# A change to a kernel

A Trainium2 kernel in Tile for eight cores. Each change is traced through the code before it is run; then its result is given, and at the end why.

## The inputs

From the reference program:

~~~python
kernel_name = 'mk_adj_resnorm_d2_adj_128_1c81bb'
~~~

The reference program's inputs, by name, type and shape, before any split over the cores:

~~~text
x: bfloat16 [2708, 128]
adj: bfloat16 [2708, 2708]
L0_gnn_msg_w: bfloat16 [128, 256]
L0_gnn_msg_b: bfloat16 [128]
L0_gnn_upd_w: bfloat16 [128, 256]
L0_gnn_upd_b: bfloat16 [128]
L0_gnn_ln_w: bfloat16 [128]
L0_gnn_ln_b: bfloat16 [128]
L1_gnn_Wq: bfloat16 [128, 128]
L1_gnn_bq: bfloat16 [128]
L1_gnn_Wk: bfloat16 [128, 128]
L1_gnn_bk: bfloat16 [128]
L1_gnn_Wv: bfloat16 [128, 128]
L1_gnn_bv: bfloat16 [128]
L1_gnn_Ws: bfloat16 [128, 128]
L1_gnn_bs: bfloat16 [128]
L1_gnn_Wb: bfloat16 [384, 1]
~~~

## The kernel

This version passes the check below. Parts that the changes do not touch are left out, as marked.

~~~python
import contextlib
import numpy as np
import ml_dtypes
import concourse.bass as bass
import concourse.tile as tile
from concourse import mybir
BF = mybir.dt.bfloat16
F32 = mybir.dt.float32
U16 = mybir.dt.uint16
I16 = mybir.dt.int16
I32 = mybir.dt.int32
U8 = mybir.dt.uint8
A = mybir.AluOpType
AX = mybir.AxisListType
ACT = mybir.ActivationFunctionType
N = 2708
D = 128
NC = 8
R = 339
P = 113
T = 3
LAST = N - R
DUP = 7 * R - LAST
COLS = NC * R
SEG = 170
NSEG = 16
K = 24
NE = 8
E = NE * 128
ECAP = 1020
LMAX = 60.0
H, C = 4, 32
def input_shard_spec():
    return {}
def kernel(tc, ins, outs):
# ... lines 36 to 67 left out
    with contextlib.ExitStack() as es:
# ... lines 69 to 73 left out
        def small():
            return ps_s.tile([128, 512], F32, name="ps_small")
        def big():
            return ps_b.tile([128, 512], F32, name="ps_big")
        def acc():
            return ps_a.tile([128, 512], F32, name="ps_acc")
        keyb = [cpool.tile([128, N], F32, name=f"key{t}") for t in range(2)]
        key = [keyb[t % 2][0:P] for t in range(T)]
        wide = cpool.tile([128, N], F32, name="wide")
        iotae = cpool.tile([P, E], I16, name="iotae")
        ones = cpool.tile([1, 128], BF, name="ones")
        pexp = cpool.tile([128, 1], F32, name="pexp")
        CH = [(0, 4 * SEG), (4 * SEG, 8 * SEG), (8 * SEG, N)]
        def key_cols(t, c0, c1):
            lo = key[t][:].bitcast(U16).rearrange("p (c two) -> p c two", two=2)[:, :, 0]
            nc.gpsimd.iota(lo[:, c0:c1], pattern=[[1, c1 - c0]], base=c0 + (DUP if c0 >= 7 * R else 0), channel_multiplier=0)
# ... lines 90 to 96 left out
        adjb = [cpool.tile([128, N], BF, name=f"adj{t}") for t in range(T)]
        adjt = [a[0:P] for a in adjb]
        cbf = cpool.tile([128, cw], BF, name="cbf")
        xall = cpool.tile([P, NC, T, D], BF, name="xall")
        xo = cpool.tile([P, T, D], BF, name="xo")
        own = cpool.tile([P, T], F32, name="own")
        wmu = cpool.tile([128, 2, 256], BF, name="wmu")
        eidx = cpool.tile([128, NE], F32, name="eidx")
        w1 = cpool.tile([128, 4, 128], BF, name="w1")
        brow = cpool.tile([1, 6, 128], BF, name="brow")
        bcol = cpool.tile([128, 3], BF, name="bcol")
        bc = cpool.tile([P, 5, 128], BF, name="bc")
# ... lines 109 to 138 left out
        trii1 = cv["trii"][:, P - 1:P]
        ident, headsel = cv["ident"], cv["headsel"]
        steps = []
        def at(when, fn, *args):
            steps.append((when, len(steps), fn, args))
        def emit():
            for _, _, fn, args in sorted(steps, key=lambda e: e[:2]):
                fn(*args)
            steps.clear()
        V, S, G, PE = nc.vector, nc.scalar, nc.gpsimd, nc.tensor
        def lnorm_stats(src, name):
            st = wk.tile([P, nc.vector.BN_STATS_DIM], F32, name=name + "_st")
            mv = wk.tile([P, nc.vector.BN_AGGR_DIM], F32, name=name + "_mv")
            rs = wk.tile([P, 1], F32, name=name + "_rs")
            nc.vector.bn_stats(out=st[:], in_=src)
            nc.vector.bn_aggr(out=mv[:], in_=st[:])
            nc.gpsimd.tensor_scalar(out=rs[:], in0=mv[:, 1:2], scalar1=1e-5, scalar2=None, op0=A.add)
            nc.gpsimd.tensor_tensor(out=rs[:], in0=rs[:], in1=pexp[0:P], op=A.pow)
            return mv, rs
        fj = cpool.tile([P, N], BF, name="fj")
        cneg = cpool.tile([128, 2], F32, name="cneg")
        nc.vector.memset(cneg[:, 1:2], -LMAX)
        x1T = cpool.tile([128, T, P], BF, name="x1T")
        lflag = cpool.tile([H, 1], BF, name="lflag")
        M = [cpool.tile([P, E], BF, name=f"M{t}") for t in range(T)]
        MT = [cpool.tile([128, NE, P], BF, name=f"MT{t}") for t in range(T)]
        MTa = [cpool.tile([128, NE, P], BF, name=f"MTa{t}") for t in range(T)]
        idxl = [cpool.tile([128, NE * 8], U16, name=f"idxl{t}") for t in range(T)]
        aii = [cpool.tile([P, 1], F32, name=f"aii{t}") for t in range(T)]
        dia = [cpool.tile([P, P], BF, name=f"dia{t}") for t in range(T)]
        W = 3 * K + 3
        tab = [cpool.tile([P, W], BF, name=f"tab{t}") for t in range(T)]
        rid = cpool.tile([P, 1], F32, name="rid")
# ... lines 172 to 174 left out
        cand = [cpool.tile([P, NSEG * 8], F32, name=f"cand{t}") for t in range(T)]
        deg = cpool.tile([P, T], F32, name="deg")
        ncap = cpool.tile([P, T], F32, name="ncap")
        sel = [cpool.tile([128, NE, 3], BF, name=f"sel{t}") for t in range(T)]
        selb = [cpool.tile([128, NE, W], BF, name=f"selb{t}") for t in range(T)]
        top = [cpool.tile([P, K], F32, name=f"top{t}") for t in range(T)]
        def halves(a, ty):
            return a[:].bitcast(ty).rearrange("p (k two) -> p k two", two=2)
        def key_copy(t, c0, c1, eng=S):
            (S.copy if eng is S else eng.tensor_copy)(out=halves(key[t], BF)[:, c0:c1, 1], in_=adjt[t][:, c0:c1])
        def seg_max(t, s):
            V.max(out=cand[t][:, 8 * s:8 * s + 8], in_=key[t][:, s * SEG:min(N, (s + 1) * SEG)])
        cnd = [cpool.tile([P, NSEG * 8], F32, name=f"cnd{t}") for t in range(T)]
        off = [cpool.tile([P, 2], F32, name=f"off{t}") for t in range(T)]
        dist = [cpool.tile([P, E], BF, name=f"dist{t}") for t in range(2)]
        po_t, kb_t, ohk_t, prod_t, rhs_t, pi_t, pq_t = {}, {}, {}, {}, {}, {}, {}
        def edge_chain(t, w):
            val = halves(top[t], BF)[:, :, 1]
            def c_cnd():
                V.scalar_tensor_tensor(out=cnd[t][:], in0=halves(cand[t], U16)[:, :, 0], scalar=own[:, t:t + 1], in1=cand[t][:], op0=A.not_equal, op1=A.mult)
            def c_max(k):
                V.max(out=top[t][:, 8 * k:8 * k + 8], in_=cnd[t][:])
            def c_rep(k):
                V.match_replace(out=cnd[t][:], in_to_replace=top[t][:, 8 * k:8 * k + 8], in_values=cnd[t][:], imm_value=0.0)
            def c_deg():
                vj = wk.tile([P, K], F32, name="vj")
                V.tensor_scalar(out=vj[:], in0=val, scalar1=0.0, scalar2=0.0, op0=A.is_gt, op1=A.add, accum_out=deg[:, t:t + 1])
            def c_pre():
                degb = wk.tile([P, 1], BF, name="degb")
                V.tensor_copy(out=degb[:], in_=deg[:, t:t + 1])
                po = po_t[t] = small()
                PE.matmul(po[0:P, 1:2], lhsT=cv["nsum"][0:P, 0:P], rhs=degb[:], start=True, stop=True)
                PE.matmul(po[0:P, 0:1], lhsT=cv["tri"][0:P, 0:P], rhs=degb[:], start=True, stop=True)
            def c_tab():
                b8 = top[t][:].bitcast(U8).rearrange("p (k four) -> p four k", four=4)
                G.tensor_copy(out=tab[t][:, 0:2 * K].rearrange("p (b k) -> p b k", b=2), in_=b8[:, 0:2, :])
                G.tensor_copy(out=tab[t][:, 2 * K:3 * K], in_=val)
            def c_off():
                V.tensor_copy(out=off[t][:], in_=po_t[t][0:P, 0:2])
            def c_off16():
                off16 = wk.tile([P, 1], U16, name="off16")
                V.tensor_copy(out=off16[:], in_=off[t][:, 0:1])
                V.tensor_copy(out=tab[t][:, 3 * K:3 * K + 2], in_=off16[:].bitcast(U8))
            def c_dist(h):
                S.activation(out=dist[t % 2][:, h * 512:(h + 1) * 512], in_=iotae[:, h * 512:(h + 1) * 512], func=ACT.Abs, bias=off[t][:, 1:2])
            def c_m(h):
                V.tensor_scalar(out=M[t][:, h * 512:(h + 1) * 512], in0=dist[t % 2][:, h * 512:(h + 1) * 512], scalar1=deg[:, t:t + 1], scalar2=None, op0=A.is_lt)
            def c_sel(h):
                pq = big()
                for i in range(4):
                    j = 4 * h + i
                    PE.matmul(pq[:, i * W:(i + 1) * W], lhsT=M[t][:, j * 128:(j + 1) * 128], rhs=tab[t][:], start=True, stop=True)
                S.copy(out=selb[t][:, 4 * h:4 * h + 4].rearrange("p a b -> p (a b)"), in_=pq[:, 0:4 * W])
            def c_kk():
                kk = kb_t[t, 0] = wk.tile([128, NE], F32, name="kk")
                V.scalar_tensor_tensor(out=kk[:], in0=selb[t][:, :, 3 * K + 1], scalar=-256.0, in1=eidx[:], op0=A.mult, op1=A.add)
            def c_kb():
                kb = kb_t[t] = wk.tile([128, NE], BF, name="kb")
                V.tensor_tensor(out=kb[:], in0=kb_t[t, 0][:], in1=selb[t][:, :, 3 * K], op=A.subtract)
            def c_ohk():
                ohk = ohk_t[t] = wk.tile([128, NE, K], BF, name="ohk")
                V.tensor_tensor(out=ohk[:], in0=cv["iotak"].unsqueeze(1).to_broadcast([128, NE, K]),
                                in1=kb_t[t][:].unsqueeze(2).to_broadcast([128, NE, K]), op=A.is_equal)
            def c_prod():
                prod = prod_t[t] = wk.tile([128, NE, 3, K], BF, name="prod")
                V.tensor_tensor(out=prod[:], in0=selb[t][:, :, 0:3 * K].rearrange("p i (b k) -> p i b k", b=3),
                                in1=ohk_t[t][:].unsqueeze(2).to_broadcast([128, NE, 3, K]), op=A.mult)
            def c_sum():
                with nc.allow_low_precision("one nonzero term a sum"):
                    V.tensor_reduce(out=sel[t][:], in_=prod_t[t][:], axis=AX.X, op=A.add)
            def c_rhs():
                rhs2 = rhs_t[t] = wk.tile([128, 2, NE, 8], BF, name="rhs2")
                V.tensor_tensor(out=rhs2[:], in0=sel[t][:, :, 0:2].rearrange("p i b -> p b i").unsqueeze(3).to_broadcast([128, 2, NE, 8]),
                                in1=cv["maskg2"].rearrange("p (b g) -> p b g", b=2).unsqueeze(2).to_broadcast([128, 2, NE, 8]), op=A.mult)
            def c_idx():
                pi = small()
                for b in range(2):
                    PE.matmul(pi[:, 0:NE * 8], lhsT=cv["r16"], rhs=rhs_t[t][:, b].rearrange("p a b -> p (a b)"), start=(b == 0), stop=(b == 1))
                V.tensor_copy(out=idxl[t][:], in_=pi[:, 0:NE * 8])
            at(w[0], c_cnd)
            for k in range(3):
# ... lines 256 to 276 left out
            at(w[2] + 2.7, lambda: G.indirect_copy(G0[t][:, 0:ECAP], dT[:], idxl[t][:], True))
        def mt_build(t, h):
            pt = big()[:].bitcast(BF)
            for i in range(4):
                PE.transpose(pt[:, i * 114:i * 114 + P], M[t][:, (4 * h + i) * 128:(4 * h + i + 1) * 128], ident[0:P, 0:P])
            S.copy(out=MT[t][:, 4 * h:4 * h + 4], in_=pt[:, 0:4 * 114].rearrange("k (s p) -> k s p", s=4)[:, :, 0:P])
        def mta_build(t, eng, h0, h1):
            eng.tensor_tensor(out=MTa[t][:, h0:h1], in0=MT[t][:, h0:h1], in1=sel[t][:, h0:h1, 2].unsqueeze(2).to_broadcast([128, h1 - h0, P]), op=A.mult)
        def diagonal(t):
            cdj = wk.tile([P, NSEG * 8], F32, name="cdj")
            V.scalar_tensor_tensor(out=cdj[:], in0=halves(cand[t], U16)[:, :, 0], scalar=own[:, t:t + 1], in1=halves(cand[t], BF)[:, :, 1],
                                   op0=A.is_equal, op1=A.mult, accum_out=aii[t][:])
            S.mul(out=dia[t][:], in_=ident[0:P, 0:P], mul=aii[t][:])
        NF = T * (4 + 3)
        fl = cpool.tile([P, NF + 2 * T], F32, name="fl")
        flb = cpool.tile([P, NF + 2 * T], BF, name="flb")
        fs = cpool.tile([1, 2], F32, name="fs")
        def negatives(t, i):
            S.activation(out=fj[:, 0:N // 4], in_=adjt[t][:, i * (N // 4):(i + 1) * (N // 4)], func=ACT.Relu, scale=-1.0, accum_out=fl[:, 4 * t + i:4 * t + i + 1])
        def row_flags(t):
            cval = halves(cand[t], BF)[:, :, 1]
            o = 4 * T + 3 * t
            S.activation(out=fj[:, 0:NSEG], in_=cval[:, 7::8], func=ACT.Sign, accum_out=fl[:, o:o + 1])
            S.activation(out=fj[:, 0:NSEG * 8], in_=cval, func=ACT.Sign, accum_out=fl[:, o + 1:o + 2])
            S.activation(out=fl[:, o + 2:o + 3], in_=off[t][:, 1:2], func=ACT.Relu, scale=-1.0, bias=ncap[:, t:t + 1])
            S.activation(out=fl[:, NF + t:NF + t + 1], in_=aii[t][:], func=ACT.Sign)
        def edge_caps():
            G.tensor_scalar(out=ncap[:], in0=deg[:], scalar1=-2.0 * ECAP, scalar2=None, op0=A.add)
        def core_flag():
            S.copy(out=fl[:, NF + T:NF + 2 * T], in_=deg[:])
            S.activation(out=flb[:, 0:4 * T], in_=fl[:, 0:4 * T], func=ACT.Sign)
            S.copy(out=flb[:, 4 * T:NF + 2 * T], in_=fl[:, 4 * T:NF + 2 * T])
            pf = small()
            PE.matmul(pf[0:1, 0:NF + 2 * T], lhsT=trii1[0:P], rhs=flb[:], start=True, stop=True)
            S.activation(out=fj[0:1, 0:2 * T], in_=pf[0:1, NF:NF + 2 * T], func=ACT.Copy, scale=-1.0, accum_out=fs[:, 0:1])
            S.activation(out=fj[0:1, 0:NF], in_=pf[0:1, 0:NF], func=ACT.Copy, accum_out=fs[:, 1:2])
            S.activation(out=yo[0:1, 0, D:D + 1], in_=fs[:, 1:2], func=ACT.Sign, bias=fs[:, 0:1])
        G0 = [cpool.tile([128, E], BF, name=f"G0_{t}") for t in range(T)]
        for t in range(T):
            nc.vector.memset(G0[t][:, ECAP:E], 0.0)
        aggT = cpool.tile([128, T, P], BF, name="aggT")
        x1 = cpool.tile([P, T, D], BF, name="x1")
        xb = cpool.tile([P, T, D], F32, name="xb")
        dT = cpool.tile([128, COLS], BF, name="dT")
        wT = cpool.tile([128, 4, 128], BF, name="wT")
        wvp = cpool.tile([128, 128], BF, name="wvp")
        bvp = cpool.tile([1, 128], BF, name="bvp")
        xoT = cpool.tile([128, R], BF, name="xoT")
        s_sb = cpool.tile([P, T, D], BF, name="s_sb")
        gd = cpool.tile([P, T, D], BF, name="gd")
        def weights(w):
            pw = small()[:].bitcast(BF)
            for i in range(2):
                PE.transpose(pw[:, i * 128:(i + 1) * 128], wmu[:, w, i * 128:(i + 1) * 128], ident)
            S.copy(out=wT[:, 2 * w:2 * w + 2].rearrange("p a b -> p (a b)"), in_=pw[:, 0:256])
        def own_xT():
            px = small()[:].bitcast(BF)
            for t in range(T):
                PE.transpose(px[:, t * 114:t * 114 + P], xo[:, t, :], ident[0:P, 0:P])
            S.copy(out=xoT[:].rearrange("k (t p) -> k t p", t=T), in_=px[:, 0:342].rearrange("k (t p) -> k t p", t=T)[:, :, 0:P])
        def own_s():
            psx = small()
            for t in range(T):
                o = psx[0:P, t * D:(t + 1) * D]
                PE.matmul(o, lhsT=xoT[:, t * P:(t + 1) * P], rhs=wT[:, 0], start=True, stop=False)
                PE.matmul(o, lhsT=ones[:, 0:P], rhs=brow[:, 0], start=False, stop=True)
            S.copy(out=s_sb[:].rearrange("p t d -> p (t d)"), in_=psx[0:P, 0:T * D])
        def own_d_msg():
            psd = small()
            for t in range(T):
                o = psd[0:P, t * D:(t + 1) * D]
                PE.matmul(o, lhsT=ident[0:P, 0:P], rhs=s_sb[:, t], start=True, stop=False)
                PE.matmul(o, lhsT=xoT[:, t * P:(t + 1) * P], rhs=wT[:, 1], start=False, stop=True)
            S.activation(out=gd[:].rearrange("p t d -> p (t d)"), in_=psd[0:P, 0:T * D], func=ACT.Gelu)
        xt_t = {}
        def d_xT(s):
            pt = big()[:].bitcast(BF)
            xt = xt_t[s] = wk.tile([128, 2 * T, P], BF, name="xt")
            for i in range(2 * T):
                PE.transpose(pt[:, i * 114:i * 114 + P], xall[:, s + i // T, i % T, :], ident[0:P, 0:P])
            S.copy(out=xt[:], in_=pt[:, 0:6 * 114].rearrange("k (s p) -> k s p", s=2 * T)[:, :, 0:P])
        def d_rows(s, h):
            pd = big()
            PE.matmul(pd[:, 0:R], lhsT=wT[:, 1], rhs=xt_t[s][:, h * T:(h + 1) * T], start=True, stop=True)
            S.copy(out=dT[:, (s + h) * R:(s + h + 1) * R].rearrange("k (p t) -> k t p", t=T),
                   in_=pd[:, 0:R].rearrange("k (t p) -> k t p", t=T))
        def w_prep():
            G.tensor_copy(out=wvp[:].rearrange("k (c h) -> k c h", h=H), in_=w1[:, 2].rearrange("k (h c) -> k c h", h=H))
            G.tensor_copy(out=bvp[:].rearrange("k (c h) -> k c h", h=H), in_=brow[:, 5].rearrange("k (h c) -> k c h", h=H))
        def x_bias():
            for t in range(T):
                G.tensor_tensor(out=xb[:, t], in0=xo[:, t], in1=bc[:, 1], op=A.add)
        pa_t, pm_t = {}, {}
        def l0_msg(t, h):
            msg = pm_t[t, h] = wk.tile([128, 4, D], BF, name=f"msg{h}")
            pm = big()
            for i in range(4):
                j = 4 * h + i
                o = pm[:, i * D:(i + 1) * D]
                PE.matmul(o, lhsT=M[t][:, j * 128:(j + 1) * 128], rhs=s_sb[:, t], start=True, stop=False)
                PE.matmul(o, lhsT=G0[t][:, j * 128:(j + 1) * 128], rhs=ident, start=False, stop=True)
            S.activation(out=msg[:].rearrange("p a b -> p (a b)"), in_=pm[:], func=ACT.Gelu)
        def l0_agg(t, h):
            if h == 0:
                pa_t[t] = acc()
            for i in range(4):
                PE.matmul(pa_t[t][:, 0:P], lhsT=pm_t[t, h][:, i], rhs=MTa[t][:, 4 * h + i], start=(h == 0 and i == 0), stop=False)
            if h == 1:
                PE.matmul(pa_t[t][:, 0:P], lhsT=gd[:, t], rhs=dia[t][:], start=False, stop=True)
                S.copy(out=aggT[:, t], in_=pa_t[t][:, 0:P])
        h_t = [cpool.tile([P, D], F32, name=f"h{t}") for t in range(T)]
        st_t = {}
        def u_gelu(t):
            pu = small()
            o = pu[0:P, 0:D]
            PE.matmul(o, lhsT=xoT[:, t * P:(t + 1) * P], rhs=wT[:, 2], start=True, stop=False)
            PE.matmul(o, lhsT=ones[:, 0:P], rhs=brow[:, 1], start=False, stop=False)
            PE.matmul(o, lhsT=aggT[:, t], rhs=wT[:, 3], start=False, stop=True)
            S.activation(out=h_t[t][:], in_=o, func=ACT.Gelu)
        def u_add(t):
            V.tensor_tensor(out=h_t[t][:], in0=h_t[t][:], in1=xo[:, t], op=A.add)
        def u_stats(t, n):
            st = st_t[t, n] = wk.tile([P, V.BN_STATS_DIM], F32, name=f"st{n}")
            V.bn_stats(out=st[:], in_=h_t[t][:])
        def u_aggr(t, n):
            mv = st_t[t, n, "mv"] = wk.tile([P, V.BN_AGGR_DIM], F32, name=f"mv{n}")
            V.bn_aggr(out=mv[:], in_=st_t[t, n][:])
        def u_rstd(t, n):
            rs = st_t[t, n, "rs"] = wk.tile([P, 1], F32, name=f"rs{n}")
            G.tensor_scalar(out=rs[:], in0=st_t[t, n, "mv"][:, 1:2], scalar1=1e-5, scalar2=None, op0=A.add)
            G.tensor_tensor(out=rs[:], in0=rs[:], in1=pexp[0:P], op=A.pow)
        def u_ln1a(t):
            V.scalar_tensor_tensor(out=h_t[t][:], in0=h_t[t][:], scalar=st_t[t, 0, "mv"][:, 0:1], in1=bc[:, 0], op0=A.subtract, op1=A.mult)
        def u_ln1b(t):
            V.scalar_tensor_tensor(out=h_t[t][:], in0=h_t[t][:], scalar=st_t[t, 0, "rs"][:], in1=xb[:, t], op0=A.mult, op1=A.add)
        def u_ln2(t):
            V.tensor_scalar(out=x1[:, t], in0=h_t[t][:], scalar1=st_t[t, 1, "mv"][:, 0:1], scalar2=st_t[t, 1, "rs"][:], op0=A.subtract, op1=A.mult)
        def u_out(t):
            pt = small()[:].bitcast(BF)
            PE.transpose(pt[:, 0:P], x1[:, t], ident[0:P, 0:P])
            V.tensor_copy(out=x1T[:, t], in_=pt[:, 0:P])
        def layer0(t, m0, m1, a0, a1, g, u, r1, r2):
            at(m0, l0_msg, t, 0)
            at(m1, l0_msg, t, 1)
            at(a0, l0_agg, t, 0)
            at(a1, l0_agg, t, 1)
            for when, fn_, a in ((g, u_gelu, ()), (u, u_add, ()), (u + .3, u_stats, (0,)), (u + .65, u_aggr, (0,)), (r1, u_rstd, (0,)), (u + .75, u_ln1a, ()),
                                 (r1 + .8, u_ln1b, ()), (r1 + 1.2, u_stats, (1,)), (r1 + 1.5, u_aggr, (1,)), (r2, u_rstd, (1,)), (r2 + .8, u_ln2, ()), (r2 + 1.2, u_out, ())):
                at(when, fn_, t, *a)
        xg = cpool.tile([128, T, NC, P], BF, name="xg")
        q = cpool.tile([P, T, D], BF, name="q")
        kvo = cpool.tile([P, T, 2 * D], BF, name="kvo")
        lii = cpool.tile([P, T, H], F32, name="lii")
        pvd = cpool.tile([P, T, D + H], BF, name="pvd")
        zb = cpool.tile([P, T], F32, name="zb")
        xrh = cpool.tile([P, T, D], F32, name="xrh")
        xs = cpool.tile([P, T, D], F32, name="xs")
        wa = cpool.tile([P, D], F32, name="wa")
        wb = cpool.tile([P, D], F32, name="wb")
        bcf = cpool.tile([128, 2], F32, name="bcf")
        kv = cpool.tile([128, COLS], F32, name="kv")
        kvb = kv[:].bitcast(BF).rearrange("k (s p t two) -> k s p t two", s=NC, t=T, two=2)
        yo = cpool.tile([P, T, D + 1], BF, name="yo")
        V.memset(yo[:, :, D:D + 1], 0.0)
        G1 = [cpool.tile([128, E], F32, name=f"G1_{t}") for t in range(T)]
        for t in range(T):
            nc.vector.memset(G1[t][:, ECAP:E], 0.0)
        nb = cpool.tile([128, 4], BF, name="nb")
        nn = cpool.tile([H, 4], F32, name="nn")
        ex = cpool.tile([H, 4], F32, name="ex")
        V.memset(ex[:, 0:2], 0.125)
        V.memset(ex[:, 2:4], 0.5)
        lab = [cpool.tile([128, D], F32, name=f"lab{i}") for i in range(2)]
        labb = [cpool.tile([128, D], BF, name=f"labb{i}") for i in range(2)]
        lna = cpool.tile([128, 2], F32, name="lna")
        def lb_gram():
            pw = small()
            for i in range(2):
                PE.matmul(pw[:, i * D:(i + 1) * D], lhsT=w1[:, i], rhs=w1[:, i], start=True, stop=True)
            for i in range(2):
                S.copy(out=lab[i][:], in_=pw[:, i * D:(i + 1) * D])
        def lb_mask():
            blk = headsel.unsqueeze(2).to_broadcast([128, H, C])
            for i in range(2):
                G.tensor_tensor(out=labb[i][:].rearrange("p (h c) -> p h c", h=H), in0=lab[i][:].rearrange("p (h c) -> p h c", h=H), in1=blk, op=A.mult)
                b = bcol[:, 2 - 2 * i:3 - 2 * i]
                G.tensor_tensor(out=nb[:, 2 + i:3 + i], in0=b, in1=b, op=A.mult)
        def lb_square():
            pw = small()
            for i in range(2):
                PE.matmul(pw[:, i * D:(i + 1) * D], lhsT=labb[i][:], rhs=labb[i][:], start=True, stop=True)
            for i in range(2):
                S.activation(out=lab[i][:], in_=pw[:, i * D:(i + 1) * D], func=ACT.Square, accum_out=lna[:, i:i + 1])
            S.copy(out=nb[:, 0:2], in_=lna[:])
        def lb_norm():
            pw = small()
            PE.matmul(pw[0:H, 0:4], lhsT=headsel, rhs=nb[:], start=True, stop=True)
            S.copy(out=nn[:], in_=pw[0:H, 0:4])
        def lb_bound():
            G.tensor_tensor(out=nn[:], in0=nn[:], in1=ex[:], op=A.pow)
            G.tensor_scalar(out=nn[:, 0:2], in0=nn[:, 0:2], scalar1=float(np.sqrt(D)), scalar2=None, op0=A.mult)
            G.tensor_tensor(out=nn[:, 0:2], in0=nn[:, 0:2], in1=nn[:, 2:4], op=A.add)
            G.tensor_tensor(out=nn[:, 0:1], in0=nn[:, 0:1], in1=nn[:, 1:2], op=A.mult)
        def lb_flag():
            S.activation(out=nn[:, 1:2], in_=nn[:, 0:1], func=ACT.Relu, bias=cneg[0:H, 1:2], scale=float(1.1 / np.sqrt(C)))
            S.activation(out=lflag[:], in_=nn[:, 1:2], func=ACT.Sign)
        ff = cpool.tile([1, 2], F32, name="ff")
        fi = cpool.tile([1, 1], I32, name="fi")
        def flag_count():
            pf = small()
            PE.matmul(pf[0:1, 0:NC], lhsT=trii1[0:P], rhs=yg[:, 0, :, D], start=True, stop=True)
            PE.matmul(pf[0:1, NC:NC + 1], lhsT=trii1[0:H], rhs=lflag[:], start=True, stop=True)
            S.activation(out=fj[0:1, 0:NC + 1], in_=pf[0:1, 0:NC + 1], func=ACT.Copy, accum_out=ff[:, 0:1])
            G.tensor_copy(out=fi[:], in_=ff[:, 0:1])
        def dense_path():
            sp = cpool
            blk = sp.tile([128, C, H], F32, name="sl_blk")
            nc.vector.tensor_copy(out=blk[:], in_=headsel.unsqueeze(1).to_broadcast([128, C, H]))
            mean = sp.tile([128, 128], F32, name="sl_mean")
            nc.vector.memset(mean[:], 1.0 / D)
            cols = sp.tile([128, 8], BF, name="sl_cols")
            for i, n in enumerate(["L0_gnn_msg_b", "L0_gnn_upd_b", "L0_gnn_ln_w", "L0_gnn_ln_b", "L1_gnn_bq", "L1_gnn_bk", "L1_gnn_bv", "L1_gnn_bs"]):
                nc.sync.dma_start(out=cols[:, i:i + 1], in_=ins[n][:].unsqueeze(1))
            wbc = sp.tile([128, 3], BF, name="sl_wbc")
            nc.sync.dma_start(out=wbc[:], in_=ins["L1_gnn_Wb"][:, :].rearrange("(a k) o -> k (a o)", a=3))
            cf = sp.tile([128, 8], F32, name="sl_cf")
            nc.vector.tensor_copy(out=cf[:], in_=cols[:])
            gw = sp.tile([128, 2], F32, name="sl_gw")
# ... lines 505 to 509 left out
            xc = sp.tile([128, 1], BF, name="sl_xc")
            cs = sp.tile([128, 16], F32, name="sl_cs")
            cb = sp.tile([128, 2], BF, name="sl_cb")
            qb = sp.tile([128, 128], BF, name="sl_qb")
            V = nc.vector
            nc.vector.tensor_copy(out=dn[:, 0:7 * R], in_=dT[:, 0:7 * R])
            nc.vector.tensor_copy(out=dn[:, 7 * R:N], in_=dT[:, 7 * R + DUP:COLS])
            def col_norm(dst, src, tmp):
                pn = small()
                nc.tensor.matmul(pn[:, 0:1], lhsT=mean[:], rhs=src, start=True, stop=True)
                V.tensor_tensor(out=tmp[:, 0:1], in0=src, in1=pn[:, 0:1], op=A.subtract)
                V.tensor_tensor(out=tmp[:, 1:2], in0=tmp[:, 0:1], in1=tmp[:, 0:1], op=A.mult)
                nc.tensor.matmul(pn[:, 1:2], lhsT=mean[:], rhs=tmp[:, 1:2], start=True, stop=True)
                V.tensor_scalar(out=tmp[:, 1:2], in0=pn[:, 1:2], scalar1=1e-5, scalar2=None, op0=A.add)
                nc.gpsimd.tensor_tensor(out=tmp[:, 1:2], in0=tmp[:, 1:2], in1=pexp[:], op=A.pow)
                V.tensor_tensor(out=dst, in0=tmp[:, 0:1], in1=tmp[:, 1:2], op=A.mult)
            with tc.For_i(0, N, 1) as i:
# ... lines 527 to 530 left out
                V.tensor_tensor(out=cs[:, 0:1], in0=pu[:, 0:1], in1=cf[:, 0:1], op=A.add)
                nc.scalar.activation(out=big_a[:], in_=dn[:], func=ACT.Gelu, bias=cs[:, 0:1])
                V.scalar_tensor_tensor(out=big_b[:], in0=big_a[:], scalar=1.0, in1=ab[:], op0=A.mult, op1=A.mult, accum_out=cs[:, 1:2])
                V.tensor_copy(out=cb[:, 0:1], in_=cs[:, 1:2])
                nc.tensor.matmul(pu[:, 1:2], lhsT=wT[:, 2], rhs=xc[:], start=True, stop=False)
                nc.tensor.matmul(pu[:, 1:2], lhsT=wT[:, 3], rhs=cb[:, 0:1], start=False, stop=True)
                nc.scalar.activation(out=cs[:, 2:3], in_=pu[:, 1:2], func=ACT.Gelu, bias=cf[:, 1:2])
                V.tensor_tensor(out=cs[:, 2:3], in0=cs[:, 2:3], in1=xc[:], op=A.add)
                col_norm(cs[:, 3:4], cs[:, 2:3], cs[:, 4:6])
# ... lines 540 to 542 left out
            for c0 in range(0, N, 512):
                c1 = min(N, c0 + 512)
                for j, (dst, w) in enumerate(((kT, w1[:, 1]), (vT, wvp[:]))):
                    pk = big()
                    nc.tensor.matmul(pk[:, 0:c1 - c0], lhsT=w, rhs=x1t[:, c0:c1], start=True, stop=True)
                    V.tensor_scalar(out=dst[:, c0:c1], in0=pk[:, 0:c1 - c0], scalar1=bcf[:, j:j + 1], scalar2=None, op0=A.add)
            with tc.For_i(0, N, 1) as i:
                nc.sync.dma_start(out=ab[:], in_=adj[bass.ds(i, 1), :].rearrange("o c -> (o c)").partition_broadcast(128))
# ... lines 551 to 555 left out
                V.tensor_tensor(out=cs[:, 1:2], in0=pu[:, 1:2], in1=cf[:, 7:8], op=A.add)
                V.tensor_scalar(out=qb[:], in0=blk[:].rearrange("p c h -> p (c h)"), scalar1=cs[:, 0:1], scalar2=None, op0=A.mult)
                V.tensor_scalar(out=big_b[:], in0=ab[:], scalar1=0.0, scalar2=-1e30, op0=A.is_equal, op1=A.mult)
                for c0 in range(0, N, 512):
                    c1 = min(N, c0 + 512)
                    pk = big()
                    nc.tensor.matmul(pk[:, 0:c1 - c0], lhsT=qb[:], rhs=kT[:, c0:c1], start=True, stop=True)
                    V.tensor_tensor(out=big_a[:, c0:c1], in0=pk[:, 0:c1 - c0], in1=big_b[:, c0:c1], op=A.add)
                V.tensor_reduce(out=cs[:, 2:3], in_=big_a[:], axis=AX.X, op=A.max)
                V.tensor_scalar(out=big_a[:], in0=big_a[:], scalar1=cs[:, 2:3], scalar2=None, op0=A.subtract)
                nc.scalar.activation(out=big_a[:], in_=big_a[:], func=ACT.Exp)
                V.scalar_tensor_tensor(out=big_b[:], in0=ab[:], scalar=0.0, in1=big_a[:], op0=A.not_equal, op1=A.mult, accum_out=cs[:, 3:4])
                V.scalar_tensor_tensor(out=big_a[:], in0=big_b[:], scalar=1.0, in1=vT[:], op0=A.mult, op1=A.mult, accum_out=cs[:, 4:5])
                V.tensor_scalar(out=cs[:, 3:4], in0=cs[:, 3:4], scalar1=1e-30, scalar2=None, op0=A.max)
                V.reciprocal(out=cs[:, 3:4], in_=cs[:, 3:4])
                V.tensor_tensor(out=cs[:, 4:5], in0=cs[:, 4:5], in1=cs[:, 3:4], op=A.mult)
                V.tensor_tensor(out=cs[:, 5:6], in0=cs[:, 4:5], in1=gw[:, 0:1], op=A.mult)
                V.scalar_tensor_tensor(out=cs[:, 5:6], in0=cs[:, 1:2], scalar=gw[:, 1:2], in1=cs[:, 5:6], op0=A.mult, op1=A.add)
                nc.tensor.matmul(pu[:, 2:3], lhsT=mean[:], rhs=cs[:, 5:6], start=True, stop=True)
                nc.scalar.activation(out=cs[:, 7:8], in_=pu[:, 2:3], func=ACT.Tanh, scale=0.5 * D)
                V.tensor_scalar(out=cs[:, 7:8], in0=cs[:, 7:8], scalar1=0.5, scalar2=0.5, op0=A.mult, op1=A.add)
                V.tensor_tensor(out=cs[:, 8:9], in0=cs[:, 1:2], in1=cs[:, 4:5], op=A.subtract)
# ... lines 578 to 580 left out
                nc.sync.dma_start(out=out[bass.ds(i, 1), :].rearrange("o c -> c o"), in_=cb[:, 1:2])
        def own_proj(t):
            pq = small()
            for i, (w, b) in enumerate(((w1[:, 0], brow[:, 2]), (w1[:, 1], brow[:, 4]), (wvp[:], bvp[:]), (w1[:, 3], brow[:, 3]))):
                o = pq[0:P, i * D:(i + 1) * D]
                PE.matmul(o, lhsT=x1T[:, t], rhs=w, start=True, stop=False)
                PE.matmul(o, lhsT=ones[:, 0:P], rhs=b, start=False, stop=True)
            S.mul(out=q[:, t], in_=pq[0:P, 0:D], mul=float(1.0 / np.sqrt(np.float32(C))))
            S.copy(out=kvo[:, t], in_=pq[0:P, D:3 * D])
            S.mul(out=xrh[:, t], in_=pq[0:P, 3 * D:4 * D], mul=0.5)
        def own_xs(t):
            G.tensor_tensor(out=xs[:, t], in0=xrh[:, t], in1=x1[:, t], op=A.add)
        def own_logit(t):
            lj = wk.tile([P, D], F32, name="lj")
            V.tensor_tensor(out=lj[:], in0=q[:, t], in1=kvo[:, t, 0:D], op=A.mult)
            pd = wk.tile([P, 1], F32, name="pd")
            V.tensor_scalar(out=pd[:], in0=aii[t][:], scalar1=0.0, scalar2=-1e4, op0=A.is_equal, op1=A.mult)
            V.tensor_reduce(out=lii[:, t], in_=lj[:].rearrange("p (h c) -> p h c", h=H), axis=AX.X, op=A.add)
            V.tensor_scalar(out=lii[:, t], in0=lii[:, t], scalar1=pd[:], scalar2=None, op0=A.add)
            S.activation(out=pvd[:, t, D:D + H], in_=lii[:, t], func=ACT.Exp)
        def own_pv(t):
            V.tensor_tensor(out=pvd[:, t, 0:D].rearrange("p (c h) -> p c h", h=H), in0=kvo[:, t, D:2 * D].rearrange("p (c h) -> p c h", h=H),
                            in1=pvd[:, t, D:D + H].unsqueeze(1).to_broadcast([P, C, H]), op=A.mult)
            zj = wk.tile([P, D], F32, name="zj")
            V.scalar_tensor_tensor(out=zj[:], in0=xrh[:, t], scalar=1.0, in1=wb[:], op0=A.mult, op1=A.mult, accum_out=zb[:, t:t + 1])
        def kv_table(t, h, split):
            s = slice(h * 4, (h + 1) * 4)
            for j, w in enumerate((w1[:, 1], wvp[:])):
                pk = big()
                PE.matmul(pk[:, 0:452], lhsT=w, rhs=xg[:, t, s], start=True, stop=True)
                o, i = kvb[:, s, :, t, j], pk[:, 0:452].rearrange("k (s p) -> k s p", s=4)
                if split and j:
                    V.tensor_scalar(out=o, in0=i, scalar1=bcf[:, j:j + 1], scalar2=None, op0=A.add)
                else:
                    S.activation(out=o, in_=i, func=ACT.Identity, bias=bcf[:, j:j + 1])
        def layer1_gather(t):
            G.indirect_copy(G1[t][:, 0:ECAP], kv[:], idxl[t][:], True)
        qe = [cpool.tile([128, E], BF, name=f"qe{t}") for t in range(T)]
        pr_t = [cpool.tile([128, E], BF, name=f"pr{t}") for t in range(2)]
        pvp_t = [cpool.tile([128, NE, D + H], BF, name=f"pvp{t}") for t in range(2)]
        pv_t, pl_t, o_t = {}, {}, {}
        den_t = [cpool.tile([P, H], F32, name=f"den{t}") for t in range(T)]
        ot_t = [cpool.tile([P, D], F32, name=f"ot{t}") for t in range(T)]
        df_t = [cpool.tile([P, D], F32, name=f"df{t}") for t in range(T)]
        o2_t = [cpool.tile([P, D], F32, name=f"o2{t}") for t in range(T)]
        z_t = cpool.tile([P, T], F32, name="z_t")
        def a_q(t, h):
            pq = big()
            PE.matmul(pq[:], lhsT=q[:, t], rhs=M[t][:, h * 512:(h + 1) * 512], start=True, stop=True)
            S.copy(out=qe[t][:, h * 512:(h + 1) * 512], in_=pq[:])
        def gcol(t):
            return G1[t][:].bitcast(BF).rearrange("p (c two) -> p c two", two=2)
        def a_prod(t, h):
            r = slice(h * 512, (h + 1) * 512)
            V.tensor_tensor(out=pr_t[t % 2][:, r], in0=qe[t][:, r], in1=gcol(t)[:, r, 0], op=A.mult)
        def a_v(t, h):
            pv = pv_t[t, h] = big()[:].bitcast(BF)
            for i in range(4):
                PE.transpose(pv[:, i * D:(i + 1) * D], gcol(t)[:, (4 * h + i) * 128:(4 * h + i + 1) * 128, 1], ident)
        def a_logit(t, h):
            pl = small()
            for i in range(4):
                j = 4 * h + i
                PE.matmul(pl[:, i * H:(i + 1) * H], lhsT=pr_t[t % 2][:, j * 128:(j + 1) * 128], rhs=headsel, start=True, stop=True)
            S.activation(out=pvp_t[t % 2][:, 4 * h:4 * h + 4, D:D + H], in_=pl[:, 0:4 * H].rearrange("p (a b) -> p a b", b=H), func=ACT.Exp)
        def a_pv(t, h):
            g = slice(4 * h, 4 * h + 4)
            pvp = pvp_t[t % 2]
            V.tensor_tensor(out=pvp[:, g, 0:D].rearrange("p a (c h) -> p a c h", h=H), in0=pv_t[t, h][:, 0:4 * D].rearrange("p (a c h) -> p a c h", a=4, h=H),
                            in1=pvp[:, g, D:D + H].unsqueeze(2).to_broadcast([128, 4, C, H]), op=A.mult)
        def a_own(t):
            po = o_t[t] = acc()
            PE.matmul(po[0:P, 0:D + H], lhsT=ident[0:P, 0:P], rhs=pvd[:, t], start=True, stop=False)
        def a_out(t, h):
            for i in range(4):
                j = 4 * h + i
                PE.matmul(o_t[t][0:P, 0:D + H], lhsT=MT[t][:, j], rhs=pvp_t[t % 2][:, j], start=False, stop=(j == NE - 1))
        def a_den(t):
            V.tensor_scalar(out=den_t[t][:], in0=o_t[t][0:P, D:D + H], scalar1=1e-30, scalar2=2.0, op0=A.max, op1=A.mult)
        def a_rec(t):
            V.reciprocal(out=den_t[t][:], in_=den_t[t][:])
        def a_div(t):
            V.tensor_tensor(out=ot_t[t][:].rearrange("p (c h) -> p c h", h=H), in0=o_t[t][0:P, 0:D].rearrange("p (c h) -> p c h", h=H),
                            in1=den_t[t][:].unsqueeze(1).to_broadcast([P, C, H]), op=A.mult)
        def a_gate(t):
            zj = wk.tile([P, D], F32, name="zj")
            V.scalar_tensor_tensor(out=zj[:], in0=ot_t[t][:], scalar=1.0, in1=wa[:], op0=A.mult, op1=A.mult, accum_out=z_t[:, t:t + 1])
            S.activation(out=z_t[:, t:t + 1], in_=z_t[:, t:t + 1], func=ACT.Tanh, bias=zb[:, t:t + 1])
        def a_diff(t):
            V.tensor_tensor(out=df_t[t][:], in0=xrh[:, t], in1=ot_t[t][:], op=A.subtract)
        def a_sum(t):
            V.tensor_tensor(out=o2_t[t][:], in0=xs[:, t], in1=ot_t[t][:], op=A.add)
        def a_mix(t):
            V.scalar_tensor_tensor(out=df_t[t][:], in0=df_t[t][:], scalar=z_t[:, t:t + 1], in1=o2_t[t][:], op0=A.mult, op1=A.add)
        def a_stats(t):
            st = st_t[t, 2] = wk.tile([P, V.BN_STATS_DIM], F32, name="st2")
            V.bn_stats(out=st[:], in_=df_t[t][:])
        def a_ln(t):
            V.tensor_scalar(out=yo[:, t, 0:D], in0=df_t[t][:], scalar1=st_t[t, 2, "mv"][:, 0:1], scalar2=st_t[t, 2, "rs"][:], op0=A.subtract, op1=A.mult)
        def layer1(t, w, r):
            for dt_, fn_, a in ((.05, a_prod, (0,)), (.1, a_v, (0,)), (.2, a_v, (1,)), (.1, a_prod, (1,)), (.6, a_logit, (0,)), (1.1, a_logit, (1,)),
                                (1.2, a_pv, (0,)), (1.3, a_own, ()), (1.4, a_out, (0,)), (1.6, a_pv, (1,)), (1.9, a_out, (1,)), (2.9, a_den, ()), (3.1, a_rec, ()),
                                (3.3, a_div, ()), (3.65, a_gate, ()), (3.8, a_diff, ()), (4.0, a_sum, ()), (4.3, a_mix, ()), (4.7, a_stats, ()), (5.05, u_aggr, (2,))):
                at(w + dt_, fn_, t, *a)
            at(r, u_rstd, t, 2)
            at(r + .9, a_ln, t)
            at(r + 1.3, send_out, t)
        def gates():
            G.tensor_tensor(out=wa[:], in0=bc[:, 2], in1=bc[:, 4], op=A.add)
            G.tensor_tensor(out=wb[:], in0=bc[:, 3], in1=bc[:, 4], op=A.subtract)
            G.tensor_copy(out=bcf[:], in_=bcol[:, 0:2])
        dum = cpool.tile([1, 1], F32, name="dum")
        V.memset(dum[:], 0.0)
        at(11.0, lambda: S.activation(out=dum[:], in_=dum[:], func=ACT.Gelu))
        at(12.0, weights, 0)
        at(12.3, weights, 1)
# ... lines 697 to 707 left out
        edge_chain(1, (25.9, 30.3, 33.0))
        edge_chain(2, (34.8, 39.1, 41.9))
        for w, fn_, a in ((16.8, d_xT, (0,)), (17.4, d_xT, (2,)), (18.0, d_rows, (0, 0)), (18.3, d_rows, (0, 1)), (18.7, d_xT, (4,)),
                          (19.3, d_rows, (2, 0)), (19.6, d_rows, (2, 1)), (20.0, d_xT, (6,)), (22.3, d_rows, (4, 0)), (23.3, d_rows, (4, 1)),
                          (23.7, d_rows, (6, 0)), (24.0, d_rows, (6, 1)), (24.6, own_xT, ()), (25.3, own_s, ()), (26.9, own_d_msg, ()),
                          (23.7, w_prep, ()), (24.5, x_bias, ()), (25.7, gates, ()),
                          (45.2, lb_gram, ()), (57.6, lb_mask, ()), (61.9, lb_square, ()), (62.5, lb_norm, ()), (74.6, lb_bound, ()), (82.0, lb_flag, ())):
            at(w, fn_, *a)
        at(32.0, diagonal, 0)
        at(28.3, mt_build, 0, 0)
        at(28.5, mt_build, 0, 1)
        at(31.6, mta_build, 0, G, 0, NE)
        layer0(0, 32.7, 33.6, 34.3, 35.1, 44.6, 45.4, 48.75, 50.6)
        at(43.6, diagonal, 1)
        at(36.8, mt_build, 1, 0)
        at(37.0, mt_build, 1, 1)
        at(40.5, mta_build, 1, G, 0, NE)
        layer0(1, 39.9, 41.6, 42.5, 44.2, 44.8, 46.2, 49.45, 51.3)
        at(44.0, diagonal, 2)
        at(44.3, mt_build, 2, 0)
        at(44.4, mt_build, 2, 1)
        at(47.1, mta_build, 2, V, 0, 4)
        at(47.6, mta_build, 2, V, 4, NE)
        layer0(2, 48.8, 49.6, 50.2, 51.0, 51.7, 52.6, 53.5, 55.3)
        z = 61.5
        for t, i, w in ((0, 0, 25.1), (0, 1, 26.2), (0, 2, 29.2), (0, 3, 46.2), (1, 0, 46.9), (1, 1, 47.6),
                        (1, 2, z + 1.2), (1, 3, z + 1.9), (2, 0, z + 2.5), (2, 1, z + 3.2), (2, 2, z + 6.9), (2, 3, z + 7.0)):
            at(w, negatives, t, i)
        yg = cpool.tile([P, T, NC, D + 1], BF, name="yg")
        with tc.manual_schedule(), contextlib.ExitStack() as ces:
            cc = None
            def open_cc(shared):
                nonlocal cc
                ces.close()
                cc = ces.enter_context(tc.collective(replica_groups=[list(range(NC))], shared_outs=[shared], sems=T))
            def send(t):
                cc.remote_dma_broadcast_einops(xg[:, t], x1T[:, t], remote_sem=cc.sems[t], repeat="R k p -> S k R p")
            def recv(t):
                cc.wait_inc(cc.sems[t], 16, acquire=[xg[:, t]])
            def send_out(t):
                cc.remote_dma_broadcast_einops(yg[:, t], yo[:, t], remote_sem=cc.sems[t], repeat="R p c -> S p R c")
            def recv_out(t):
                cc.wait_inc(cc.sems[t], 16, acquire=[yg[:, t]])
                p0 = -(-(DUP - t) // T)
                nc.sync.dma_start(out=out[0:7 * R, :].rearrange("(s p t) c -> p s t c", s=7, t=T)[:, :, t], in_=yg[:, t, 0:7, 0:D])
                nc.sync.dma_start(out=out[LAST:N, :].rearrange("(p t) c -> p t c", t=T)[p0:P, t], in_=yg[p0:P, t, 7, 0:D])
            at(51.9, open_cc, xg[:])
            at(52.2, send, 0)
            at(52.9, send, 1)
            at(57.0, send, 2)
            at(54.2, recv, 0)
            at(56.1, recv, 1)
            at(58.9, recv, 2)
            for h in range(2):
                at(54.3 + .7 * h, kv_table, 0, h, False)
                at(56.6 + 1. * h, kv_table, 1, h, False)
                at(59.0 + .1 * h, kv_table, 2, h, True)
            at(52.9, own_proj, 0)
            at(53.3, own_proj, 1)
            at(60.3, own_proj, 2)
            at(52.1, lambda: S.activation(out=dum[:], in_=dum[:], func=ACT.Exp))
            for t in range(T):
                at((57.5, 57.9, z + .5)[t], own_xs, t)
                at((57.3, 57.9, 60.9)[t], own_logit, t)
                at((58.2, 58.5, 61.5)[t], own_pv, t)
                at(z + 3.9 * t - .2, layer1_gather, t)
                for h in range(2):
                    at(z + (.2, 5.9, 9.7)[t] + .5 * h, a_q, t, h)
                at(58.8, row_flags, t)
            at(57.55, edge_caps)
            at(z + 10.7, core_flag)
            e = z + 11.7
            at(e - .1, lambda: open_cc(yg[:]))
            layer1(0, z + 3.9, e + .1)
            layer1(1, z + 7.8, e + 1.9)
            layer1(2, e, e + 5.3)
            for t in range(T):
                at(e + 8. + t, recv_out, t)
            at(e + 12., flag_count)
            emit()
        fv = nc.values_load(fi[0:1, 0:1], min_val=0, max_val=NC + H)
        with tc.If(fv > 0):
            dense_path()
~~~

## The check

Each version is built for the chip and then run in the instruction-level simulator with its race detector on. The run must end, and the outputs must be finite and agree with the reference within bounds. A version can fail by a data race, a semaphore race, a deadlock, NaN or inf, wrong values, a read of memory that it has not written, or a refusal by the build. The simulator fills memory that was never written with NaN and refuses most reads of bytes that still belong to an earlier tile. Tile gives a tile its slot at its first write; tiles of one tag take their slots in the order in which the code first writes them, while other ready work may be reordered; a deadlock over slots is found when the kernel is built. The race detector takes semaphore waits and drains, with what follows from them, as order. Queue order serves between TensorE's matmuls and transposes, except in the row-tile case below; on another engine it does not order a compute instruction's write after an earlier compute instruction's read, whatever the distance. It also counts as data races, when nothing orders them, two engines on one PSUM bank and 32-partition quadrant, reads included; two matmuls from different row tiles of one tiling mode into one bank and quadrant; and two Pool instructions in which different Q7 cores both read or both write the same 16 partitions, the cores being counted from each operand's start partition. A wait on an engine's compute instruction covers its earlier compute instructions. Most reads of SBUF or PSUM bytes last written under another tensor's name are refused, padding included.

## Change 1, to the kernel above

~~~diff
--- before.py
+++ after.py
@@ -287,15 +287,15 @@
             V.scalar_tensor_tensor(out=cdj[:], in0=halves(cand[t], U16)[:, :, 0], scalar=own[:, t:t + 1], in1=halves(cand[t], BF)[:, :, 1],
                                    op0=A.is_equal, op1=A.mult, accum_out=aii[t][:])
             S.mul(out=dia[t][:], in_=ident[0:P, 0:P], mul=aii[t][:])
-        NF = T * (4 + 3)
+        NF = T * (1 + 3)
         fl = cpool.tile([P, NF + 2 * T], F32, name="fl")
         flb = cpool.tile([P, NF + 2 * T], BF, name="flb")
         fs = cpool.tile([1, 2], F32, name="fs")
-        def negatives(t, i):
-            S.activation(out=fj[:, 0:N // 4], in_=adjt[t][:, i * (N // 4):(i + 1) * (N // 4)], func=ACT.Relu, scale=-1.0, accum_out=fl[:, 4 * t + i:4 * t + i + 1])
+        def negatives(t):
+            V.tensor_scalar(out=fj[:], in0=adjt[t][:], scalar1=0.0, scalar2=0.0, op0=A.min, op1=A.add, accum_out=fl[:, t:t + 1])
         def row_flags(t):
             cval = halves(cand[t], BF)[:, :, 1]
-            o = 4 * T + 3 * t
+            o = T + 3 * t
             S.activation(out=fj[:, 0:NSEG], in_=cval[:, 7::8], func=ACT.Sign, accum_out=fl[:, o:o + 1])
             S.activation(out=fj[:, 0:NSEG * 8], in_=cval, func=ACT.Sign, accum_out=fl[:, o + 1:o + 2])
             S.activation(out=fl[:, o + 2:o + 3], in_=off[t][:, 1:2], func=ACT.Relu, scale=-1.0, bias=ncap[:, t:t + 1])
@@ -304,13 +304,13 @@
             G.tensor_scalar(out=ncap[:], in0=deg[:], scalar1=-2.0 * ECAP, scalar2=None, op0=A.add)
         def core_flag():
             S.copy(out=fl[:, NF + T:NF + 2 * T], in_=deg[:])
-            S.activation(out=flb[:, 0:4 * T], in_=fl[:, 0:4 * T], func=ACT.Sign)
-            S.copy(out=flb[:, 4 * T:NF + 2 * T], in_=fl[:, 4 * T:NF + 2 * T])
+            S.activation(out=flb[:, 0:T], in_=fl[:, 0:T], func=ACT.Sign, scale=-1.0)
+            S.copy(out=flb[:, T:NF + 2 * T], in_=fl[:, T:NF + 2 * T])
             pf = small()
             PE.matmul(pf[0:1, 0:NF + 2 * T], lhsT=trii1[0:P], rhs=flb[:], start=True, stop=True)
             S.activation(out=fj[0:1, 0:2 * T], in_=pf[0:1, NF:NF + 2 * T], func=ACT.Copy, scale=-1.0, accum_out=fs[:, 0:1])
             S.activation(out=fj[0:1, 0:NF], in_=pf[0:1, 0:NF], func=ACT.Copy, accum_out=fs[:, 1:2])
-            S.activation(out=yo[0:1, 0, D:D + 1], in_=fs[:, 1:2], func=ACT.Sign, bias=fs[:, 0:1])
+            S.activation(out=yo[0:1, T - 1, D:D + 1], in_=fs[:, 1:2], func=ACT.Sign, bias=fs[:, 0:1])
         G0 = [cpool.tile([128, E], BF, name=f"G0_{t}") for t in range(T)]
         for t in range(T):
             nc.vector.memset(G0[t][:, ECAP:E], 0.0)
@@ -420,7 +420,12 @@
             at(m1, l0_msg, t, 1)
             at(a0, l0_agg, t, 0)
             at(a1, l0_agg, t, 1)
-            for when, fn_, a in ((g, u_gelu, ()), (u, u_add, ()), (u + .3, u_stats, (0,)), (u + .65, u_aggr, (0,)), (r1, u_rstd, (0,)), (u + .75, u_ln1a, ()),
+            at(g, u_gelu, t)
+            if u is None:
+                at(r1, u_rstd, t, 0)
+                at(r2, u_rstd, t, 1)
+                return
+            for when, fn_, a in ((u, u_add, ()), (u + .3, u_stats, (0,)), (u + .65, u_aggr, (0,)), (r1, u_rstd, (0,)), (u + .75, u_ln1a, ()),
                                  (r1 + .8, u_ln1b, ()), (r1 + 1.2, u_stats, (1,)), (r1 + 1.5, u_aggr, (1,)), (r2, u_rstd, (1,)), (r2 + .8, u_ln2, ()), (r2 + 1.2, u_out, ())):
                 at(when, fn_, t, *a)
         xg = cpool.tile([128, T, NC, P], BF, name="xg")
@@ -484,7 +489,7 @@
         fi = cpool.tile([1, 1], I32, name="fi")
         def flag_count():
             pf = small()
-            PE.matmul(pf[0:1, 0:NC], lhsT=trii1[0:P], rhs=yg[:, 0, :, D], start=True, stop=True)
+            PE.matmul(pf[0:1, 0:NC], lhsT=trii1[0:P], rhs=yg[:, T - 1, :, D], start=True, stop=True)
             PE.matmul(pf[0:1, NC:NC + 1], lhsT=trii1[0:H], rhs=lflag[:], start=True, stop=True)
             S.activation(out=fj[0:1, 0:NC + 1], in_=pf[0:1, 0:NC + 1], func=ACT.Copy, accum_out=ff[:, 0:1])
             G.tensor_copy(out=fi[:], in_=ff[:, 0:1])
@@ -717,22 +722,24 @@
         at(28.3, mt_build, 0, 0)
         at(28.5, mt_build, 0, 1)
         at(31.6, mta_build, 0, G, 0, NE)
-        layer0(0, 32.7, 33.6, 34.3, 35.1, 44.6, 45.4, 48.75, 50.6)
-        at(43.6, diagonal, 1)
+        layer0(0, 32.7, 33.6, 34.3, 35.1, 35.8, None, 43.2, 48.65)
+        for w, fn_, a in ((38.85, u_add, (0,)), (39.75, u_stats, (0, 0)), (40.7, u_aggr, (0, 0)), (41.2, u_ln1a, (0,)),
+                          (44.4, u_ln1b, (0,)), (44.7, u_stats, (0, 1)), (45.0, u_aggr, (0, 1)), (49.45, u_ln2, (0,)), (50.1, u_out, (0,))):
+            at(w, fn_, *a)
+        at(45.8, diagonal, 1)
         at(36.8, mt_build, 1, 0)
         at(37.0, mt_build, 1, 1)
-        at(40.5, mta_build, 1, G, 0, NE)
-        layer0(1, 39.9, 41.6, 42.5, 44.2, 44.8, 46.2, 49.45, 51.3)
-        at(44.0, diagonal, 2)
-        at(44.3, mt_build, 2, 0)
-        at(44.4, mt_build, 2, 1)
+        at(40.6, mta_build, 1, G, 0, NE)
+        layer0(1, 41.3, 41.8, 43.0, 44.5, 45.0, 46.1, 49.4, 50.95)
+        at(46.0, diagonal, 2)
+        at(44.8, mt_build, 2, 0)
+        at(44.9, mt_build, 2, 1)
         at(47.1, mta_build, 2, V, 0, 4)
         at(47.6, mta_build, 2, V, 4, NE)
         layer0(2, 48.8, 49.6, 50.2, 51.0, 51.7, 52.6, 53.5, 55.3)
-        z = 61.5
-        for t, i, w in ((0, 0, 25.1), (0, 1, 26.2), (0, 2, 29.2), (0, 3, 46.2), (1, 0, 46.9), (1, 1, 47.6),
-                        (1, 2, z + 1.2), (1, 3, z + 1.9), (2, 0, z + 2.5), (2, 1, z + 3.2), (2, 2, z + 6.9), (2, 3, z + 7.0)):
-            at(w, negatives, t, i)
+        z = 61.3
+        for t, w in ((0, 57.1), (1, 58.2), (2, 58.3)):
+            at(w, negatives, t)
         yg = cpool.tile([P, T, NC, D + 1], BF, name="yg")
         with tc.manual_schedule(), contextlib.ExitStack() as ces:
             cc = None
@@ -751,31 +758,31 @@
                 p0 = -(-(DUP - t) // T)
                 nc.sync.dma_start(out=out[0:7 * R, :].rearrange("(s p t) c -> p s t c", s=7, t=T)[:, :, t], in_=yg[:, t, 0:7, 0:D])
                 nc.sync.dma_start(out=out[LAST:N, :].rearrange("(p t) c -> p t c", t=T)[p0:P, t], in_=yg[p0:P, t, 7, 0:D])
-            at(51.9, open_cc, xg[:])
-            at(52.2, send, 0)
-            at(52.9, send, 1)
+            at(50.3, open_cc, xg[:])
+            at(50.7, send, 0)
+            at(52.8, send, 1)
             at(57.0, send, 2)
-            at(54.2, recv, 0)
-            at(56.1, recv, 1)
+            at(52.9, recv, 0)
+            at(54.3, recv, 1)
             at(58.9, recv, 2)
             for h in range(2):
-                at(54.3 + .7 * h, kv_table, 0, h, False)
-                at(56.6 + 1. * h, kv_table, 1, h, False)
+                at(53.0 + .7 * h, kv_table, 0, h, False)
+                at(54.8 + .7 * h, kv_table, 1, h, False)
                 at(59.0 + .1 * h, kv_table, 2, h, True)
-            at(52.9, own_proj, 0)
-            at(53.3, own_proj, 1)
+            at(51.9, own_proj, 0)
+            at(56.6, own_proj, 1)
             at(60.3, own_proj, 2)
             at(52.1, lambda: S.activation(out=dum[:], in_=dum[:], func=ACT.Exp))
             for t in range(T):
-                at((57.5, 57.9, z + .5)[t], own_xs, t)
-                at((57.3, 57.9, 60.9)[t], own_logit, t)
-                at((58.2, 58.5, 61.5)[t], own_pv, t)
+                at((57.5, 59.4, z + .5)[t], own_xs, t)
+                at((57.3, 59.3, 60.9)[t], own_logit, t)
+                at((58.2, 61.4, 61.5)[t], own_pv, t)
                 at(z + 3.9 * t - .2, layer1_gather, t)
                 for h in range(2):
-                    at(z + (.2, 5.9, 9.7)[t] + .5 * h, a_q, t, h)
-                at(58.8, row_flags, t)
-            at(57.55, edge_caps)
-            at(z + 10.7, core_flag)
+                    at(z + (.2, 1.2, 2.2)[t] + .5 * h, a_q, t, h)
+                at((57.0, z + 7.7, z + 9.9)[t], row_flags, t)
+            at(56.95, edge_caps)
+            at(z + 14.2, core_flag)
             e = z + 11.7
             at(e - .1, lambda: open_cc(yg[:]))
             layer1(0, z + 3.9, e + .1)
~~~

### Trace

1. The diff, in its order:
- `NF = T * (1 + 3)`: NF 21 becomes 12. `fl` and `flb` become 18 wide, from 27.
- `negatives(t)`: one Vector `tensor_scalar` over all N columns into `fj`, with accumulator `fl[:, t]`.
- `row_flags`: offset `o = T + 3 * t`.
- `core_flag`: Sign over `fl[:, 0:T]` with scale -1. The flag cell moves to `yo[0:1, T - 1, D]`.
- `layer0`: `u_gelu` is placed alone; with `u is None` only the two `u_rstd` follow.
- `flag_count`: reads `yg[:, T - 1, :, D]`.
- Schedule: layer 0 of tiles 0 and 1, `diagonal` 1 and 2, `mt_build` 2, `mta_build` 1; z = 61.3; new `negatives` times.
- Collective part: `open_cc`, sends, receives, `kv_table`, `own_proj`, `own_*`, `a_q`, `row_flags`, `edge_caps` and `core_flag` times.

2. Flag columns. `negatives` writes 0, 1, 2. `row_flags` writes o..o+2: t=0 gives 3..5, t=1 gives 6..8, t=2 gives 9..11. It also writes NF+t = 12..14, and `S.copy(out=fl[:, NF + T:NF + 2 * T]` writes 15..17. All 18 columns are covered. The two copies into `flb` cover 0..2 and 3..17. The matmul's 18 columns fit its 512-column tile.

3. Sign of the negatives test. `op0=A.min` with 0.0 and `op1=A.add` accumulate a sum ≤ 0, and `func=ACT.Sign, scale=-1.0` turns a negative sum into 1. For an input without negatives the flag is 0. `adjt[t]` is [113, 2708] bf16 in SBUF, as is `fj`, and the accumulator is fp32 in SBUF, so the operands are legal for the Vector engine.

4. Does `fj`, now shared by Vector and Scalar writers, race? Vector writes it at 57.1, 58.2 and 58.3; Scalar writes it in `row_flags(0)` at 57.0, then at 69.0 and 71.2, in `core_flag` and in `flag_count`. These are writes to one declared tile in ordinary Tile code, for which Tile generates the semaphores. No raw wait is removed here, so the pair is ordered by the tracked tile accesses.

5. Does the flag reach the receivers? `core_flag` is at 61.3 + 14.2 = 75.5. e = 73.0. `layer1(2, e, e + 5.3)` puts `send_out(2)` at 78.3 + 1.3 = 79.6, after 75.5. The cell is row T-1 = 2 of `yo`, which is what send 2 carries. `recv_out(2)` is at 83.0 and `flag_count` at 85.0, reading slice 2. The earlier sends of slices 0 and 1 carry the zeros of `V.memset(yo[:, :, D:D + 1], 0.0)`. The move is consistent.

6. `fl` inputs before `core_flag`: `row_flags` at 57.0, 69.0, 71.2; `edge_caps` at 56.95 just ahead of the first, so `ncap` is written. `aii[0]` comes from `diagonal` at 32.0, `aii[1]` from 45.8, `aii[2]` from 46.0, all earlier.

7. Layer 0, tile 0. Agg at 34.3 and 35.1, `u_gelu` 35.8, add 38.85, stats 39.75, aggr 40.7, ln1a 41.2, rstd 43.2, ln1b 44.4, stats 44.7, aggr 45.0, rstd 48.65, ln2 49.45, out 50.1. Each reads what the one before wrote. `send(0)` at 50.7 follows the out at 50.1, and `open_cc` at 50.3 precedes it.

8. Layer 0, tile 1: is every operand of `l0_agg` written before it is read? By `layer0(1, 41.3, 41.8, 43.0, 44.5, 45.0, 46.1, 49.4, 50.95)` the parameters are m0 = 41.3, m1 = 41.8, a0 = 43.0, a1 = 44.5, g = 45.0.
- `l0_agg(1, 0)` at 43.0 uses `MTa[1]`, whose build is at 40.6 from `MT[1]` at 36.8 and 37.0, and `pm_t[1, 0]` from 41.3. Fine.
- `l0_agg(1, 1)` at 44.5 uses `pm_t[1, 1]` from 41.8 and then, since h == 1, `PE.matmul(pa_t[t][:, 0:P], lhsT=gd[:, t], rhs=dia[t][:], start=False, stop=True)` with `dia[1]`.
- `dia[1]` is written only by `S.mul(out=dia[t][:], ...)` in `diagonal`, which is now `at(45.8, diagonal, 1)`.

So the read is at 44.5 and the write at 45.8. Before the change the pair was 43.6 for the write and 44.2 for the read.

9. Could the emission reorder them? `emit` runs `sorted(steps, key=lambda e: e[:2])`, so time decides first, and 44.5 < 45.8. The functions run in that order, thus the matmul is traced while nothing has written `dia[1]`. `dia` is one tile per t (`name=f"dia{t}"`), so `dia[0]` from 32.0 does not serve. Dependencies are recorded from the order of tracing: the later `S.mul` becomes a write after that read, not its producer. The tile also gets its slot only at its first write, so the read precedes even the slot. No other printed line writes `dia`; the left-out lines 172 to 174 and 697 to 707 are not visible, but nothing printed initialises it.

10. Tile 2: `diagonal` 46.0, agg 50.2 and 51.0, so `dia[2]` is written first. `mt_build(2)` at 44.8 and 44.9 precedes `mta_build(2)` at 47.1 and 47.6. This one is sound.

11. Remaining order of tile 1: add 46.1, aggr 46.75, rstd 49.4, ln1b 50.2, aggr 50.9, rstd 50.95, ln2 51.75, out 52.15, `send(1)` 52.8. `own_proj(1)` 56.6, logit 59.3, xs 59.4, pv 61.4, `a_own(1)` at 61.3 + 7.8 + 1.3 = 70.4. Closed.

12. Receives: `recv(0)` 52.9 after `send(0)` and `send(1)`; `kv_table(0)` 53.0; `recv(1)` 54.3, `kv_table(1)` 54.8 and 55.5. All cores run the same order and no wait precedes the send it needs. `a_q` at z + .2 to z + 2.7 ends before `a_v(0)` at z + 4.0, so no held big() tile straddles them, and `q[2]` from 60.3 precedes 63.5.

13. Weighing. The flags, the sends and the normalisation moves hold. One fault is certain on every schedule: the closing matmul of `l0_agg(1, 1)` takes `dia[1]`, 113 by 113 bf16, before `diagonal(1)` has written it. It would be met as a read of a tile never written, whether while building or in the simulator. NaN in the aggregate would be only its consequence, and a builder refusal the less likely label. The forecast is failure by that read.

Verdict before the run: it reads memory that it has not written, or goes out of bounds (chance of passing: 4 in 100).

### Result

The version read memory that it had not written, or went out of bounds.

~~~text
concourse.bass_interp.WorkerFailure: Worker process crashed during simulation: 1 (exit code 1), 2 (exit code 1), 3 (exit code 1), 4 (exit code 1), 5 (exit code 1), 6 (exit code 1), 7 (exit code 1), 8 (exit code 1)
Worker 1 raised RuntimeError: Attempt to read data for sbuf tensor dia1_192 (id: 45) accessed memory that's uninitialized
(The other workers' errors are in this exception's `raised`, and on stderr.)
~~~

## Trying a fix

Steps 8 and 9 found it: the message's `dia1_192` (id 45) is `dia[1]`, read at 44.5 but written from 45.8 by `diagonal(1)`; all eight workers stop. A repair needs that write before 44.5; 43.6 restores it without delaying the aggregation.

~~~diff
--- before.py
+++ after.py
@@ -727,5 +727,5 @@
                           (44.4, u_ln1b, (0,)), (44.7, u_stats, (0, 1)), (45.0, u_aggr, (0, 1)), (49.45, u_ln2, (0,)), (50.1, u_out, (0,))):
             at(w, fn_, *a)
-        at(45.8, diagonal, 1)
+        at(43.6, diagonal, 1)
         at(36.8, mt_build, 1, 0)
         at(37.0, mt_build, 1, 1)
~~~

At 43.6 `diagonal(1)` is traced before `l0_agg(1, 1)` at 44.5, so the matmul depends on the `S.mul`. `cand[1]`, `own` and `ident` were ready at that time in the passing kernel too. `diagonal(2)` at 46.0 already precedes 51.0. No tile or byte is added. The remaining risk is a fault hidden by the early crash, in the moved collective calls; steps 10 to 12 found none. Chance of passing: 91 in 100.

The patched version passed the check.

The pass confirms that the write of `dia[1]` at 43.6, ahead of the read at 44.5, cures the fault, and that no second fault lay behind it in the simulator; the patched version was not run on a chip. It adds no wait beyond the matmul's own need for the diagonal. It gives up only the change's later place for `diagonal(1)`; `diagonal(2)` at 46.0 needs no mending, since its read is at 51.0.

## Why change 1 failed

The deciding rule is that Tile takes dependencies from the order in which the code issues accesses, here set by `sorted(steps, key=lambda e: e[:2])`: a write issued after a read cannot supply it. Before the change, 43.6 against 44.2 protected these lines. A chip would be harmed as well: by the code, the matmul would add `gd` times whatever bytes lie there. The failing version was not run on a chip.

The trace in hindsight. Steps 8 and 9 decided it, and they hold. By the code, step 7's "Each reads what the one before wrote" is inexact: `u_rstd(0, 0)` at 43.2 reads the `mv` that `u_aggr` wrote at 40.7, not what `u_ln1a` wrote at 41.2; the order still holds. The result settles step 13's doubt about where the read would be met: the build completed and the simulator raised the error. Step 9 set aside the left-out lines 172 to 174 and 697 to 707; the message shows that nothing there had written what was read. The pass of the patched version bears out, in the simulator only, that the lines closed in steps 2 to 7 and 10 to 12 bring no failure of this check, since they stand unchanged in it but for the time of `diagonal(1)`; it does not show that a raised flag would be computed and delivered as steps 3 and 5 say.

To carry over. When a change moves steps in a time-sorted emission list, compare for each moved writer its new time with the times of the reads that need it, and for each moved reader its new time with the writes it needs; at equal times the order of the `at` calls decides. Here the writer of `dia[1]` went later than the aggregation that uses it.
